# A change to a kernel

A Trainium2 kernel in raw Bass for eight cores. Each change is traced through the code before it is run; then its result is given, and at the end why.

## The inputs

From the reference program:

~~~python
kernel_name = 'mk_adaln_d1_jaxref_1024_5c5384'
~~~

The reference program's inputs, by name, type and shape, before any split over the cores:

~~~text
L0_attn_x: float32 [8, 4096, 1024]
L0_attn_W_qkv: float32 [1024, 3072]
L0_attn_b_qkv: float32 [3072]
L0_attn_ln_w: float32 [1024]
L0_attn_ln_b: float32 [1024]
L0_ffn_router_w: float32 [1024, 4]
L0_ffn_router_b: float32 [4]
L0_ffn_load_balancer: float32 [4]
L0_ffn_sw_w1: float32 [1024, 4096]
L0_ffn_sw_w3: float32 [1024, 4096]
L0_ffn_sw_w2: float32 [4096, 1024]
L0_ffn_me_eq_w: float32 [1024, 1024]
L0_ffn_me_eq_b: float32 [1024]
L0_ffn_me_wv: float32 [1024, 1024]
L0_ffn_me_bv: float32 [1024]
L0_ffn_me_wo: float32 [1024, 1024]
L0_ffn_me_bo: float32 [1024]
L0_ffn_me_c1w: float32 [1024, 2048]
L0_ffn_me_c1b: float32 [2048]
L0_ffn_me_c2w: float32 [2048, 1024]
L0_ffn_me_c2b: float32 [1024]
L0_ffn_ce_syn_w: float32 [1024, 1024]
L0_ffn_ce_syn_b: float32 [1024]
L0_ffn_ce_wv: float32 [1024, 1024]
L0_ffn_ce_bv: float32 [1024]
L0_ffn_ce_wo: float32 [1024, 1024]
L0_ffn_ce_bo: float32 [1024]
L0_ffn_ce_n1g: float32 [1024]
L0_ffn_ce_n1b: float32 [1024]
L0_ffn_ce_f1w: float32 [1024, 2048]
L0_ffn_ce_f1b: float32 [2048]
L0_ffn_ce_f2w: float32 [2048, 1024]
L0_ffn_ce_f2b: float32 [1024]
L0_ffn_ce_n2g: float32 [1024]
L0_ffn_ce_n2b: float32 [1024]
L0_ffn_ce_gen_w: float32 [1024, 1024]
L0_ffn_ce_gen_b: float32 [1024]
L0_ffn_ml_w1: float32 [1024, 4096]
L0_ffn_ml_b1: float32 [4096]
L0_ffn_ml_w2: float32 [4096, 1024]
L0_ffn_ml_b2: float32 [1024]
L0_c: float32 [8, 1024]
L0_wmod: float32 [1024, 6144]
~~~

## The kernel

This version passes the check below. Parts that the changes do not touch are left out, as marked.

~~~python
import contextlib
import itertools
import numpy as np
import ml_dtypes
import concourse.bass as bass
import concourse.mybir as mybir
from concourse.bass_utils import run_bass_kernel_spmd
F32 = mybir.dt.float32
BF16 = mybir.dt.bfloat16
AF = mybir.ActivationFunctionType
ALU = mybir.AluOpType
B, T, D = 8, 4096, 1024
# ... lines 13 to 25 left out
V_MLB1 = 23
# ... lines 27 to 33 stand in the diff
        self.value = {}
        self.counting = True
    def sig(self, sem, key=None, by=1):
        self.now[sem] = self.now.get(sem, 0) + by
        if key is not None:
            self.value[sem, key] = self.now[sem]
        return by
    def at(self, sem, key):
        return self.value.get((sem, key), 1) if self.counting else self.value[sem, key]
    def rewind(self):
        self.now = {}
# ... lines 45 to 57 left out
def build_nc():
# ... lines 59 to 65 left out
    for nm, n in SLOTS.items():
        dt_in(nm, [n, 128, SLOT])
    for nm in WHOLE:
# ... lines 69 to 85 left out
    def sbt(name, shape, dtype=F32):
        return es.enter_context(nc.sbuf_tensor(name, shape, dtype))
    with es:
# ... lines 89 to 95 left out
        hA = sbt("hA", [128, 8, 512], BF16)
        sT = sbt("sT", [128, 1536], BF16)
        xb = sbt("xb", [128, 4, 512], BF16)
        sq = sbt("sq", [128, 4, 512], BF16)
        var = sbt("var", [128, 2, 512])
# ... lines 101 to 104 left out
        stmp = sbt("stmp", [128, 4, 512], BF16)
# ... lines 106 to 110 left out
        sums = sbt("sums", [128, 128], BF16)
# ... lines 112 to 132 left out
        P = [es.enter_context(nc.psum_tensor(f"p{i}", [128, 512], F32)) for i in range(8)]
# ... lines 134 to 138 left out
        S = {n: es.enter_context(nc.semaphore(n)) for n in names}
        C = Counts()
        acc = accs[:, :].rearrange("p (fc t) -> p fc t", t=1024)
        hbuf = hbufs[:, :].rearrange("p (fc t) -> p fc t", t=1024)
        u = us[:, :].rearrange("p (k t) -> p k t", t=1024)
        xh = xzs[:, :].rearrange("p (fc t) -> p fc t", t=512)
# ... lines 145 to 152 left out
        kT, synL, mwo = matrix(acc16[:, 0:8192]), matrix(acc16[:, 8192:16384]), matrix(acc16[:, 8192:16384])
        cwv, e1t = matrix(us[:, 0:8192]), matrix(us[:, 0:8192])
        f1t, e2t = matrix(us[:, 8192:16384]), matrix(us[:, 8192:16384])
        mwv = matrix(hbufs[:, :])
        whole = {"kT": kT, "cwv": cwv, "synL": synL, "mwv": mwv, "mwo": mwo}
        image = {"m0": images(hbufs[:, :], 4), "m2": images(acc16[:, 0:8192], 4),
                 "m1": images(acc16[:, 0:16384], 8)}
        ckc, b2c, t1c, t1m, t2m, bqk = [bcol[:, i, :] for i in range(6)]
        c0c = bcol[:, 6, 0:1]
# ... lines 162 to 168 stand in the diff
            o = (ringpos.get(key, 0) % NSLOT) * SLOT
# ... lines 170 to 188 left out
        def tensor(t):
            turn = {"F": 0, "A": 0}
            frees = {}
            def claim(i, key):
                bank_of[key] = i
                if i in frees:
                    sem, k = frees[i]
                    t.wait_ge(S[sem], C.at(sem, k))
                return P[i]
# ... lines 198 to 221 left out
            def group(p, lhs, rhs, key, n=8, cols=slice(0, 512)):
# ... lines 223 to 252 stand in the diff
                                if i % 2 == 0:
                                    w = weights((hh, "m0", i // 2), 256)
# ... lines 255 to 265 left out
                            group(take("A", key, "dve"),
                                  lambda k: hA[:, k, tt * 128:(tt + 1) * 128],
                                  lambda k: held[k // 4][:, k % 4, :], key)
# ... lines 269 to 275 stand in the diff
                            for tt in range(4):
                                for k in range(8):
                                    m = t.matmul(p[:, tt:tt + 1],
# ... lines 279 to 286 stand in the diff
                            key = (hh, "s", j)
                            t.wait_ge(S["act"], C.at("act", (hh, "k", 7)))
                            group(take("A", key, "dve"),
# ... lines 290 to 297 stand in the diff
                            p = take("A", key, "act")
                            js = [j for j in (2, 5, 3, 4, 1, 0) if j in key_tiles(hh)]
                            for j in js:
                                lo, hi = span_of(j)
                                n = (hi - lo + 1) * 128
                                m = t.matmul(p[:, lo * 128:(hi + 1) * 128],
                                             vring[:, ring6(hh, j - 2), dc * 128:(dc + 1) * 128],
# ... lines 305 to 324 stand in the diff
                    if mc % 2 == 0:
# ... lines 326 to 332 left out
            def product(nm, lhs, rhs_of, blocks, work, steps, extra=None, by_parts=False):
                count = 0
                ringed = isinstance(rhs_of, str)
                for j in blocks:
                    if by_parts:
                        part_weight("kT", 0)
                    if ringed:
                        rhs = [weights((0, rhs_of, 2 * j + kh), 512) for kh in range(2)]
                    for m in range(8):
                        if by_parts and m % 2 == 0 and m:
                            part_weight("kT", m // 2)
                        key = (nm, j, m)
                        p = take("F", key, "act")
                        for k in range(8):
                            r = rhs[k // 4][:, k % 4, :] if ringed else rhs_of[:, k, half(j)]
                            mt = t.matmul(p[:], lhs[:, k, m * 128:(m + 1) * 128], r, start=k == 0,
                                          stop=k == 7 and extra is None)
                        if extra is not None:
                            for c in range(4):
                                mt = t.matmul(p[:, c * 128:(c + 1) * 128],
                                              extra[:, j * 4 + c, m * 128:(m + 1) * 128],
                                              identb[:], start=False, stop=c == 3)
                        mt.then_inc(S["mm"], C.sig("mm", key))
                        if count < steps:
                            next(work)
                            if (nm, 8 * j + m) in TWICE:
                                next(work)
                            count += 1
                    if ringed and rhs_of in COLUMN_OF:
                        nm_of, src = COLUMN_OF[rhs_of]
                        column((nm_of, j),
                               lambda m: [rhs[k // 4][:, k % 4, m * 128:(m + 1) * 128]
                                          for k in range(8)], src, 4)
                    if ringed:
                        release((0, rhs_of, 2 * j))
                        release((0, rhs_of, 2 * j + 1))
# ... lines 369 to 397 left out
            def run(work, steps):
                for s in range(steps):
# ... lines 400 to 411 stand in the diff
            column("t1c", of_whole(cwv), "bs", 8)
            key_constant()
            bias_rows()
            t.wait_ge(S["act"], C.at("act", ("f1t", 1, 7)))
            product("m2", f1t, "cwo", range(1), a, 6, synL)
# ... lines 417 to 423 stand in the diff
            product("e1t", mwv, "eqT", range(1, 2), a, 8)
            modulation(32, 40)
# ... lines 426 to 437 stand in the diff
                if q + 1 < NQ:
# ... lines 439 to 505 left out
                def project(nm, nchunks, rhs, evac, first, between):
                    for c in range(nchunks):
                        if c % 2 == 0:
                            w = weights((q, nm, first + c // 2), 256)
                        off = (c % 2) * 128
                        for n in range(2):
                            key = (q, nm, first // 8, c, n)
                            group(take("F", key, evac), lambda k: w[:, k, off:off + 128],
                                  lambda k: rhs[:, k, half(n)], key)
# ... lines 515 to 546 stand in the diff
                project("f1", 16, z, "act", 0, nothing)
                for fc in range(8):
                    w = weights((q, "f2", fc), 128)
                    for n in range(2):
                        key = (q, "f2", 0, fc, n)
                        p = take("F", key, "dve")
                        for k in range(16):
# ... lines 554 to 556 left out
                            m = t.matmul(p[:], w[:, k, :], u[:, k, half(n)], start=k == 0,
# ... lines 558 to 565 stand in the diff
                out_stage("ml2", 0, ("act", "ml1"))
                project("ml1", 16, hbuf, "act", 8, nothing)
# ... lines 568 to 570 left out
        def scalar(s):
            def sig(key):
                return C.sig("act", key)
            def rstd_of(key, n):
                s.wait_ge(S["dve"], C.at("dve", key + ("var",)))
                s.activation(var[:, n, :], var[:, n, :], AF.Ln, bias=epsc[:, 0:1]).then_inc(
                    S["act"], sig(key + ("ln",)))
                s.wait_ge(S["act"], C.at("act", key + ("ln",)))
                s.activation(rstd[:, n, :], var[:, n, :], AF.Exp, scale=-0.5).then_inc(
                    S["act"], sig(key + ("rstd",)))
            def attention(hh):
                for st in range(STEPS):
# ... lines 583 to 613 stand in the diff
                                             P[bank_of[hh, "k", i]][
                                                 :, first * 128:(first + cnt) * 128].rearrange(
# ... lines 616 to 655 stand in the diff
                                         bias=modc[:, 24 + fc:25 + fc],
# ... lines 657 to 659 left out
            def product(nm, blocks, work, steps, image_of=None):
                count = 0
                for j in blocks:
                    for m in range(8):
                        key = (nm, j, m)
                        s.wait_ge(S["mm"], C.at("mm", key))
                        p = P[bank_of[key]][:]
                        if image_of is None:
                            out = image[nm][:, 2 * j:2 * j + 2, m, :]
                            p = p.rearrange("p (i n) -> p i n", n=256)
                        else:
                            out = image_of[:, m, half(j)]
                        s.activation(out, p, AF.Copy).then_inc(S["act"], sig(key))
                        if count < steps:
                            next(work)
                            if (nm, 8 * j + m) in TWICE:
                                next(work)
                            count += 1
            def store_images(nm, n, flat):
                s.wait_ge(S["act"], C.at("act", (nm, n // 2 - 1, 7)))
                s.dma_start(out=fused_sc[nm].rearrange("i p n -> p i n"),
                            in_=flat.rearrange("p (i n) -> p i n", i=n)).then_inc(S[nm + "st"], 16)
            def run(work, steps):
                for st in range(steps):
                    next(work)
# ... lines 685 to 689 left out
            s.wait_ge(S["const"], C.at("const", "all"))
# ... lines 691 to 713 stand in the diff
                S["act"], sig(("gate", 1)))
            def ffn(q):
# ... lines 716 to 718 left out
                def router(k):
# ... lines 720 to 723 left out
                    if 14 <= k <= 21:
# ... lines 725 to 729 left out
                        s.activation(grow[:, e, half(n)], P[bank_of[key]][:], AF.Copy).then_inc(
                            S["act"], sig(key))
                def evac(key, out, func, bias):
                    s.wait_ge(S["mm"], C.at("mm", key))
                    s.activation(out, P[bank_of[key]][:], func, bias=bias).then_inc(
                        S["act"], sig(key))
# ... lines 736 to 742 stand in the diff
                                         AF.Copy).then_inc(S["act"], sig((q, nm, n, "mb")))
                        if c == 3:
                            rstd_of((q, nm, n), n)
                for part in range(2):
                    for c in range(16):
                        for n in range(2):
# ... lines 749 to 754 left out
                            s.activation(stmp[:, i % 4, :], P[bank_of[key]][:], AF.Silu).then_inc(
# ... lines 756 to 793 left out
        def vector(v):
            def done(key):
                v.wait_ge(S["dve"], C.at("dve", key))
            def sig(key):
                return C.sig("dve", key)
            def attention(hh):
                def normalise(nm, pair, out):
                    if pair == 0:
                        v.wait_ge(S["act"], C.at("act", (hh, nm, "rstd")))
                    for fc in (2 * pair, 2 * pair + 1):
                        if fc >= 4:
                            v.wait_ge(S["act"], C.at("act", (hh, out, fc - 4)))
                        v.tensor_tensor(xb[:, fc % 4, :], xh[:, fc, :], P[6][:],
                                        ALU.subtract).then_inc(S["dve"], sig((hh, nm, "sub", fc)))
                    for fc in (2 * pair, 2 * pair + 1):
                        done((hh, nm, "sub", fc))
                        v.tensor_mul(xb[:, fc % 4, :], xb[:, fc % 4, :], rstd[:, 0, :]).then_inc(
                            S["dve"], sig((hh, nm, "mul", fc)))
                def variance(nm, after):
# ... lines 813 to 818 stand in the diff
                        if s == 0 and hh:
# ... lines 820 to 845 stand in the diff
                            n, o = (hi - lo + 1) * 128, (lo - (j - 2)) * 128
                            v.wait_ge(S["mm"], C.at("mm", (hh, "s", j)))
                            slot = ring6(hh, j - 2)
                            v.scalar_tensor_tensor(sT[:, S_AT[j]:S_AT[j] + n],
                                                   P[bank_of[hh, "s", j]][:, 0:n],
# ... lines 851 to 867 stand in the diff
                        if fc >= 3:
                            done((hh, "x1", fc - 3))
                        v.tensor_tensor(tmp, hA[:, fc, :], meanb[:, 0, :], ALU.subtract).then_inc(
# ... lines 871 to 875 left out
                        done((hh, "x1 mul", fc))
                        v.scalar_tensor_tensor(xh[:, fc, :], tmp,
# ... lines 878 to 887 stand in the diff
                v.tensor_copy(hl[:, :, 0], src).then_inc(S["dve"], sig(("high", nm)))
                done(("high", nm))
                v.tensor_tensor(hl[:, :, 1], src, hl[:, :, 0], ALU.subtract).then_inc(
                    S["dve"], sig(("hl", nm)))
            def column(key, out, first, nout):
# ... lines 893 to 896 left out
                else:
                    v.tensor_tensor(out, ps[:, 0:2 * nout:2], first, ALU.add).then_inc(
# ... lines 899 to 919 left out
            def run(work, steps):
                for s in range(steps):
                    next(work)
            v.memset(epsc[:], EPS).then_inc(S["dve"], sig("eps"))
            v.wait_ge(S["const"], C.at("const", "all"))
            v.tensor_scalar(sums[:], ones[:], RINV, None, ALU.mult).then_inc(S["dve"], sig("sums"))
            high_low("bk", vecs[:, V_BK, :])
# ... lines 927 to 933 stand in the diff
# ... lines 934 to 936 left out
            done("bqk")
# ... lines 938 to 944 stand in the diff
            column("wkb", bcol[:, 7, :], None, 8)
            done("wkb")
# ... lines 947 to 951 left out
            v.tensor_copy(c0c, P[bank_of["c0"]][:, 0:1]).then_inc(S["dve"], sig("c0"))
            v.wait_ge(S["mm"], C.at("mm", "rb"))
            v.tensor_copy(rbl[:], P[bank_of["rb"]][:, 0:4]).then_inc(S["dve"], sig("rb"))
            for h in range(2):
                v.wait_ge(S["mm"], C.at("mm", ("bv", h)))
                v.tensor_copy(bvrows[:, half(h)], P[bank_of["bv", h]][:]).then_inc(
# ... lines 958 to 963 left out
            v.tensor_tensor(b2c, b2c, vecs[:, V_SYNB, :], ALU.add).then_inc(S["dve"], sig("b2 all"))
# ... lines 965 to 968 left out
# ... lines 969 to 975 stand in the diff
# ... lines 976 to 978 left out
            done("cb")
# ... lines 980 to 995 stand in the diff
# ... lines 996 to 1000 left out
                def add_waiting():
                    key, g, fc, n = waiting.pop()
                    done(key)
                    v.scalar_tensor_tensor(acc[:, fc, half(n)], gtmp[:, g, :],
                                           dcols[:, DC_GB + fc:DC_GB + fc + 1], acc[:, fc, half(n)],
                                           ALU.mult, ALU.add).then_inc(
# ... lines 1007 to 1045 left out
                def two(out, a, b, op, key):
# ... lines 1047 to 1097 left out
                            v.tensor_tensor(var[:, n, :], P[bank_of[q, nm, n, "meansq"]][:],
                                            var[:, n, :], ALU.subtract).then_inc(
                                S["dve"], sig((q, nm, n, "var")))
# ... lines 1101 to 1121 left out
                for part in range(2):
                    for c in range(16):
                        for n in range(2):
# ... lines 1125 to 1128 left out
                            v.tensor_mul(u[:, c, half(n)], stmp[:, i % 4, :],
                                         P[bank_of[q, "u3", part, c, n]][:]).then_inc(
# ... lines 1131 to 1134 left out
                            next(work, None)
# ... lines 1136 to 1148 stand in the diff
                        if fc >= 2:
                            done((q, "n1", "pair", fc // 2 - 1, n))
                        v.tensor_mul(sq[:, 2 * n + fc % 2, :], z[:, fc, half(n)],
                                     z[:, fc, half(n)]).then_inc(
                            S["dve"], sig((q, "n1", "sq", fc, n)))
# ... lines 1154 to 1160 stand in the diff
                for fc in range(8):
                    for n in range(2):
                        key = (q, "f2", 0, fc, n)
                        v.wait_ge(S["mm"], C.at("mm", key))
                        v.scalar_tensor_tensor(z[:, fc, half(n)], P[bank_of[key]][:],
                                               vecs[:, V_F2B, fc:fc + 1], z[:, fc, half(n)],
                                               ALU.add, ALU.add).then_inc(S["dve"], sig(key))
# ... lines 1168 to 1174 stand in the diff
                    for n in range(2):
# ... lines 1176 to 1285 left out
def _host_inputs(inputs):
# ... lines 1287 to 1309 left out
    shared = dict(
        wmod=_columns(inputs["L0_wmod"], 8, 256),
        qT=_columns(wqkv[:, 0:1024].T, 4, 512), kT=_columns(wqkv[:, 1024:2048].T, 8, 256),
        wv=_columns(wqkv[:, 2048:3072], 4, 512),
        cwv=whole(f["ce_wv"]),
        synL=_columns(f["ce_syn_w"].T, 8, 512), cwo=_columns(f["ce_wo"], 4, 512),
# ... lines 1316 to 1342 left out
~~~

## The check

Each version is built for the chip and then run in the instruction-level simulator with its race detector on. The run must end, and the outputs must be finite and agree with the reference within bounds. A version can fail by a data race, a semaphore race, a deadlock, NaN or inf, wrong values, a read of memory that it has not written, or a refusal by the build. The simulator fills memory that was never written with NaN and refuses most reads of bytes that still belong to an earlier tile.

## Change 1, to the kernel above

~~~diff
--- before.py
+++ after.py
@@ -27,7 +27,9 @@
 DC_CAPL, DC_CBPL, DC_GA, DC_GB, DC_GW, DC_GB2 = 0, 8, 16, 24, 32, 40
 NSLOT = 8
 SLOT = 2048
-STEPS = 48
+STEPS = 42
+TREE = [0, 1, 1, 2, 1, 2, 2, 3]
+FOLD = {1: [(0, 1)], 3: [(1, 2), (0, 1)], 5: [(1, 2)], 7: [(2, 3), (1, 2), (0, 1)]}
 class Counts:
     def __init__(self):
         self.now = {}
@@ -162,7 +164,8 @@
         BHL = {"bk": 0, "bq": 1, "bqk": 2, "bs": 3, "t1c": 4, "be": 5, "t1m": 6, "t2m": 7}
         def half(n):
             return slice(n * 512, (n + 1) * 512)
-        TWICE = {("m1", i) for i in (18, 19, 28, 29, 30, 31)}
+        PROJ = [0, 3, 6, 9, 12, 14, 16]
+        TWICE = {("m1", i) for i in (17, 28, 30, 31)}
         loads, ringpos = [], {}
         bank_of = {}
         def wview(key, n):
@@ -223,30 +226,24 @@
                 for k in range(n):
                     m = t.matmul(p[:, cols], lhs(k), rhs(k), start=k == 0, stop=k == n - 1)
                 m.then_inc(S["mm"], C.sig("mm", key))
-            def stat(key, i, n, mean_rhs, sq_rhs, bm, bq):
-                if i == 0:
-                    claim(bm, key + ("mean",))
-                    claim(bq, key + ("meansq",))
-                if mean_rhs is not None:
-                    t.matmul(P[bm][:], sums[:], mean_rhs[0], start=i == 0, stop=mean_rhs[1])
-                t.matmul(P[bq][:], sums[:], sq_rhs, start=i == 0, stop=i == n - 1).then_inc(
-                    S["mm"], C.sig("mm", key + ("stat", i)))
+            def stat(key, bm, bq, mean, square):
+                claim(bm, key + ("mean",))
+                claim(bq, key + ("meansq",))
+                t.matmul(P[bm][:], sums[:], mean, start=True, stop=True)
+                t.matmul(P[bq][:], sums[:], square, start=True, stop=True).then_inc(
+                    S["mm"], C.sig("mm", key + ("stat",)))
+            def half_stat(hh, nm):
+                t.wait_ge(S["dve"], C.at("dve", (hh, nm, "folded")))
+                stat((hh, nm), 6, 7, xb[:, 0, :], sq[:, 0, :])
+                frees[6] = ("act", (hh, nm, "mb")) if nm == "lna" else ("dve", (hh, nm, "sub", 7))
+                frees[7] = ("dve", (hh, nm, "var"))
             def attention(hh):
                 held = {}
                 for s in range(STEPS):
-                    if 1 <= s <= 4:
-                        for fc in (2 * s - 2, 2 * s - 1):
-                            t.wait_ge(S["act"], C.at("act", (hh, "ln1", "sq", fc)))
-                            pair = None
-                            if fc % 2 == 0:
-                                t.wait_ge(S["dve"], C.at("dve", (hh, "ln1", "xb", fc // 2)))
-                                pair = xb[:, fc // 2, :], fc == 6
-                            stat((hh, "ln1"), fc, 8, pair, sq[:, fc % 4, :], 6, 7)
-                        if s == 4:
-                            frees[6] = ("dve", (hh, "ln1", "sub", 7))
-                            frees[7] = ("dve", (hh, "ln1", "var"))
-                    if 13 <= s <= 16:
-                        for i in range(4 * (s - 13), 4 * (s - 13) + 4):
+                    if s == 4:
+                        half_stat(hh, "ln1")
+                    if 10 <= s <= 15:
+                        for i in range(PROJ[s - 10], PROJ[s - 9]):
                             if i == 0:
                                 t.wait_ge(S["act"], C.at("act", (hh, "h1", 7)))
                             if i < 8:
@@ -269,7 +266,7 @@
                             if tt == 3:
                                 release((hh, "wv", 2 * dv))
                                 release((hh, "wv", 2 * dv + 1))
-                        if s == 16:
+                        if s == 15:
                             key = (hh, "keyb")
                             t.wait_ge(S["dve"], C.at("dve", "wkb16"))
                             p = take("A", key, "dve")
@@ -279,8 +276,8 @@
                                                  hA[:, k, tt * 128:(tt + 1) * 128],
                                                  wkb[:, k:k + 1], start=k == 0, stop=k == 7)
                             m.then_inc(S["mm"], C.sig("mm", key))
-                    if 17 <= s <= 19:
-                        for j in (2 * s - 34, 2 * s - 33):
+                    if 16 <= s <= 18:
+                        for j in (2 * s - 32, 2 * s - 31):
                             if j not in key_tiles(hh):
                                 continue
                             lo, hi = span_of(j)
@@ -290,8 +287,8 @@
                                   lambda k: kring[:, ring6(hh, j - 2), k, :],
                                   lambda k: hA[:, k, lo * 128:(hi + 1) * 128], key,
                                   cols=slice(0, (hi - lo + 1) * 128))
-                    if 20 <= s <= 23:
-                        for dc in (2 * s - 40, 2 * s - 39):
+                    if 19 <= s <= 22:
+                        for dc in (2 * s - 38, 2 * s - 37):
                             if dc == 0:
                                 t.wait_ge(S["dve"], C.at("dve", (hh, "s", 5)))
                             key = (hh, "o", dc)
@@ -305,20 +302,10 @@
                                              sT[:, S_AT[j]:S_AT[j] + n],
                                              start=j == js[0], stop=j == js[-1])
                             m.then_inc(S["mm"], C.sig("mm", key))
-                    if 22 <= s <= 25:
-                        for fc in (2 * s - 44, 2 * s - 43):
-                            t.wait_ge(S["dve"], C.at("dve", (hh, "lna", "sq", fc)))
-                            stat((hh, "lna"), fc, 8, (hA[:, fc, :], fc == 7), sq[:, fc % 4, :], 6, 7)
-                        if s == 25:
-                            frees[6] = ("act", (hh, "lna", "mb"))
-                            frees[7] = ("dve", (hh, "lna", "var"))
-                    if 31 <= s <= 38:
-                        fc = s - 31
-                        t.wait_ge(S["act"], C.at("act", (hh, "ln2", "sq", fc)))
-                        stat((hh, "ln2"), fc, 8, (xb[:, fc % 4, :], fc == 7), sq[:, fc % 4, :], 6, 7)
-                        if fc == 7:
-                            frees[6] = ("dve", (hh, "ln2", "sub", 7))
-                            frees[7] = ("dve", (hh, "ln2", "var"))
+                    if s == 24:
+                        half_stat(hh, "lna")
+                    if s == 35:
+                        half_stat(hh, "ln2")
                     yield
             def modulation(first, last):
                 for mc in range(first, last):
@@ -400,12 +387,12 @@
                     next(work)
             a = itertools.chain(attention(0), attention(1))
             product("m0", kT, "qT", range(1), a, 0, None, True)
-            product("m0", kT, "qT", range(1, 2), a, 8)
+            product("m0", kT, "qT", range(1, 2), a, 5)
             whole_weight("cwv")
             part_weight("synL", 0)
             product("f1t", cwv, synL, range(1), a, 0)
             part_weight("synL", 1)
-            product("f1t", cwv, synL, range(1, 2), a, 1)
+            product("f1t", cwv, synL, range(1, 2), a, 2)
             t.wait_ge(S["act"], C.at("act", "silc"))
             modulation(0, 16)
             column("wkb", of_whole(kT), "bq", 8)
@@ -417,7 +404,7 @@
             ahead("mwv")
             product("m2", f1t, "cwo", range(1, 2), a, 8, synL)
             modulation(16, 24)
-            run(a, 4)
+            run(a, 3)
             whole_weight("mwv")
             product("e1t", mwv, "eqT", range(1), a, 8)
             modulation(24, 32)
@@ -426,12 +413,11 @@
             column("t1m", of_whole(mwv), "be", 8)
             whole_weight("mwo")
             t.wait_ge(S["act"], C.at("act", ("e1t", 1, 7)))
-            product("e2t", mwo, e1t, range(1), a, 5)
-            product("e2t", mwo, e1t, range(1, 2), a, 8)
+            product("e2t", mwo, e1t, range(1), a, 2)
+            product("e2t", mwo, e1t, range(1, 2), a, 6)
             column("t2m", of_whole(mwo), "t1m", 8)
             t.wait_ge(S["act"], C.at("act", ("e2t", 1, 7)))
             product("m1", e2t, "c1", range(4), a, 32)
-            run(a, 2)
             modulation(40, 48)
             def ffn(q):
                 work = iter(())
@@ -515,32 +501,26 @@
                         if c % 2 == 1:
                             release((q, nm, first + c // 2))
                         between(c)
-                def norm_stat(nm, p):
+                def norm_stat(nm):
                     for n in range(2):
-                        t.wait_ge(S["dve"], C.at("dve", (q, nm, "pair", p, n)))
+                        t.wait_ge(S["dve"], C.at("dve", (q, nm, "folded", n)))
                         bm, bq = (6, 7) if n == 0 else (4, 5)
-                        stat((q, nm, n), p, 4, (xb[:, n, :], p == 3), xb[:, 2 + n, :], bm, bq)
-                        if p == 3:
-                            frees[bm] = ("act", (q, nm, n, "mb"))
-                            frees[bq] = ("dve", (q, nm, n, "var"))
+                        stat((q, nm, n), bm, bq, xb[:, n, :], xb[:, 2 + n, :])
+                        frees[bm] = ("act", (q, nm, n, "mb"))
+                        frees[bq] = ("dve", (q, nm, n, "var"))
                 for part in range(2):
                     e0_hidden(part)
                     out_stage("w2", part, ("dve", "u"))
                 for left in work:
                     pass
-                def stats_behind(nm):
-                    def between(c):
-                        if c in (2, 4, 6):
-                            norm_stat(nm, c // 2 - 1)
-                    return between
                 def last_stat(nm):
                     def between(c):
                         if c == 0:
-                            norm_stat(nm, 3)
+                            norm_stat(nm)
                     return between
                 def nothing(c):
                     return None
-                project("m2", 8, hbuf, "act", 0, stats_behind("n1"))
+                project("m2", 8, hbuf, "act", 0, nothing)
                 project("m1", 16, hbuf, "act", 0, last_stat("n1"))
                 out_stage("c2", 0, ("act", "m1"))
                 t.wait_ge(S["dve"], C.at("dve", (q, "n1", "out", 7, 1)))
@@ -558,8 +538,6 @@
                                          stop=k == 15)
                         m.then_inc(S["mm"], C.sig("mm", key))
                     release((q, "f2", fc))
-                    if fc in (2, 4, 6):
-                        norm_stat("n2", fc // 2 - 1)
                 project("ml1", 16, hbuf, "act", 0, last_stat("n2"))
                 t.wait_ge(S["dve"], C.at("dve", (q, "n2", "out", 7, 1)))
                 project("gen", 8, z, "dve", 0, nothing)
@@ -583,31 +561,31 @@
                     if st <= 3:
                         s.wait_ge(S[f"xload{st}"], 16 * (hh + 1))
                         for fc in (2 * st, 2 * st + 1):
-                            if fc >= 4:
-                                s.wait_ge(S["mm"], C.at("mm", (hh, "ln1", "stat", fc - 4)))
-                            s.activation(sq[:, fc % 4, :], xh[:, fc, :], AF.Square).then_inc(
+                            if fc in (2, 4, 6):
+                                s.wait_ge(S["dve"], C.at("dve", (hh, "ln1", "sq fold", fc - 1)))
+                            s.activation(sq[:, TREE[fc], :], xh[:, fc, :], AF.Square).then_inc(
                                 S["act"], sig((hh, "ln1", "sq", fc)))
-                    if st == 5:
-                        s.wait_ge(S["mm"], C.at("mm", (hh, "ln1", "stat", 7)))
+                    if st == 4:
+                        s.wait_ge(S["mm"], C.at("mm", (hh, "ln1", "stat")))
                         s.activation(var[:, 0, :], P[6][:], AF.Square).then_inc(
                             S["act"], sig((hh, "ln1", "msq")))
-                    if st == 7:
+                    if st == 5:
                         rstd_of((hh, "ln1"), 0)
-                    if 9 <= st <= 12:
-                        if st == 9 and hh == 0:
+                    if 6 <= st <= 9:
+                        if st == 6 and hh == 0:
                             s.wait_ge(S["dve"], C.at("dve", "ca"))
-                        if st == 9 and hh:
+                        if st == 6 and hh:
                             s.wait_ge(S["h2st"], 16 * (hh if hh == 1 else hh - 1))
-                        for fc in (2 * st - 18, 2 * st - 17):
+                        for fc in (2 * st - 12, 2 * st - 11):
                             s.wait_ge(S["dve"], C.at("dve", (hh, "ln1", "mul", fc)))
                             s.activation(hA[:, fc, :], xb[:, fc % 4, :], AF.Identity,
                                          bias=modc[:, fc:fc + 1],
                                          scale=dcols[:, DC_CAPL + fc:DC_CAPL + fc + 1]).then_inc(
                                 S["act"], sig((hh, "h1", fc)))
-                    if 13 <= st <= 14:
-                        if st == 13 and hh == 0:
+                    if 10 <= st <= 12:
+                        if st == 10 and hh == 0:
                             s.wait_ge(S["dve"], C.at("dve", ("ck", 1)))
-                        for i in range(4 * (st - 13), 4 * (st - 13) + 4):
+                        for i in range(PROJ[st - 10], min(8, PROJ[st - 9])):
                             s.wait_ge(S["mm"], C.at("mm", (hh, "k", i)))
                             for first, cnt, slot in segments(hh):
                                 s.activation(kring[:, slot:slot + cnt, i, :],
@@ -616,40 +594,40 @@
                                                  "p (s t) -> p s t", t=128),
                                              AF.Identity, bias=ckc[:, i:i + 1]).then_inc(
                                     S["act"], sig((hh, "k", i)))
-                    if 20 <= st <= 23:
-                        for dc in (2 * st - 40, 2 * st - 39):
+                    if 19 <= st <= 22:
+                        for dc in (2 * st - 38, 2 * st - 37):
                             s.wait_ge(S["mm"], C.at("mm", (hh, "o", dc)))
                             s.activation(hA[:, dc, :], P[bank_of[hh, "o", dc]][:], AF.Copy).then_inc(
                                 S["act"], sig((hh, "o", dc)))
-                    if st == 26:
-                        s.wait_ge(S["mm"], C.at("mm", (hh, "lna", "stat", 7)))
+                    if st == 24:
+                        s.wait_ge(S["mm"], C.at("mm", (hh, "lna", "stat")))
                         s.activation(var[:, 0, :], P[6][:], AF.Square).then_inc(
                             S["act"], sig((hh, "lna", "msq")))
                         s.activation(meanb[:, 0, :], P[6][:], AF.Copy).then_inc(
                             S["act"], sig((hh, "lna", "mb")))
-                    if st == 28:
+                    if st == 25:
                         rstd_of((hh, "lna"), 0)
-                    if 30 <= st <= 37:
-                        fc = st - 30
+                    if 26 <= st <= 33:
+                        fc = st - 26
                         s.wait_ge(S["dve"], C.at("dve", (hh, "x1", fc)))
-                        if fc >= 4:
-                            s.wait_ge(S["mm"], C.at("mm", (hh, "ln2", "stat", fc - 4)))
-                        s.activation(xb[:, fc % 4, :], xh[:, fc, :], AF.Copy).then_inc(
+                        if fc in (2, 4, 6):
+                            s.wait_ge(S["dve"], C.at("dve", (hh, "ln2", "sq fold", fc - 1)))
+                        s.activation(xb[:, TREE[fc], :], xh[:, fc, :], AF.Copy).then_inc(
                             S["act"], sig((hh, "ln2", "xb", fc)))
-                        s.activation(sq[:, fc % 4, :], xh[:, fc, :], AF.Square).then_inc(
+                        s.activation(sq[:, TREE[fc], :], xh[:, fc, :], AF.Square).then_inc(
                             S["act"], sig((hh, "ln2", "sq", fc)))
-                    if st == 39:
-                        s.wait_ge(S["mm"], C.at("mm", (hh, "ln2", "stat", 7)))
+                    if st == 35:
+                        s.wait_ge(S["mm"], C.at("mm", (hh, "ln2", "stat")))
                         s.activation(var[:, 0, :], P[6][:], AF.Square).then_inc(
                             S["act"], sig((hh, "ln2", "msq")))
-                    if st == 41:
+                    if st == 36:
                         rstd_of((hh, "ln2"), 0)
-                    if st == 43 and hh == 0:
+                    if st == 37 and hh == 0:
                         s.wait_ge(S["dve"], C.at("dve", "cb"))
-                    if st == 43 and hh == 1:
+                    if st == 37 and hh == 1:
                         s.wait_ge(S["mm"], C.at("mm", "t1m"))
-                    if 43 <= st <= 46:
-                        for fc in (2 * st - 86, 2 * st - 85):
+                    if 37 <= st <= 40:
+                        for fc in (2 * st - 74, 2 * st - 73):
                             s.wait_ge(S["dve"], C.at("dve", (hh, "ln2", "mul", fc)))
                             out = hbuf[:, fc, half(1)] if hh == 1 else hA[:, fc, :]
                             s.activation(out, xb[:, fc % 4, :], AF.Identity,
@@ -691,23 +669,22 @@
             s.activation(silc[:], cfm[:], AF.Silu).then_inc(S["act"], sig("silc"))
             a = itertools.chain(attention(0), attention(1))
             product("m0", range(1), a, 0)
-            product("m0", range(1, 2), a, 8)
+            product("m0", range(1, 2), a, 5)
             store_images("m0", 4, hbufs[:, :])
             product("f1t", range(1), a, 0, f1t)
-            product("f1t", range(1, 2), a, 1, f1t)
+            product("f1t", range(1, 2), a, 2, f1t)
             product("m2", range(1), a, 6)
             product("m2", range(1, 2), a, 8)
             store_images("m2", 4, acc16[:, 0:8192])
             s.wait_ge(S["dve"], C.at("dve", ("mod", 23)))
             s.activation(gsign[:, 1, :], modc[:, 16:24], AF.Abs).then_inc(
                 S["act"], sig(("gate", 0)))
-            run(a, 4)
+            run(a, 3)
             product("e1t", range(2), a, 16, e1t)
-            product("e2t", range(1), a, 5, e2t)
-            product("e2t", range(1, 2), a, 8, e2t)
+            product("e2t", range(1), a, 2, e2t)
+            product("e2t", range(1, 2), a, 6, e2t)
             s.wait_ge(S["m2st"], 16)
             product("m1", range(4), a, 32)
-            run(a, 2)
             store_images("m1", 8, acc16[:, 0:16384])
             s.wait_ge(S["dve"], C.at("dve", ("mod", 47)))
             s.activation(gsign[:, 3, :], modc[:, 40:48], AF.Abs).then_inc(
@@ -736,7 +713,7 @@
                 def norm(nm, c):
                     for n in range(2):
                         if c == 1:
-                            s.wait_ge(S["mm"], C.at("mm", (q, nm, n, "stat", 3)))
+                            s.wait_ge(S["mm"], C.at("mm", (q, nm, n, "stat")))
                             s.activation(var[:, n, :], P[bank_of[q, nm, n, "mean"]][:],
                                          AF.Square).then_inc(S["act"], sig((q, nm, n, "msq")))
                             s.activation(meanb[:, n, :], P[bank_of[q, nm, n, "mean"]][:],
@@ -813,6 +790,16 @@
                     v.wait_ge(S["act"], C.at("act", (hh, nm, after)))
                     v.tensor_tensor(var[:, 0, :], P[7][:], var[:, 0, :], ALU.subtract).then_inc(
                         S["dve"], sig((hh, nm, "var")))
+                def fold(nm, buf, what, fc):
+                    for to, other in FOLD[fc]:
+                        v.tensor_tensor(buf[:, to, :], buf[:, to, :], buf[:, other, :],
+                                        ALU.add).then_inc(S["dve"], sig((hh, nm, what, fc)))
+                        done((hh, nm, what, fc))
+                def fold_squares(nm, fc):
+                    v.wait_ge(S["act"], C.at("act", (hh, nm, "sq", fc)))
+                    fold(nm, sq, "sq fold", fc)
+                    if fc == 7:
+                        C.value["dve", (hh, nm, "folded")] = C.now["dve"]
                 for s in range(STEPS):
                     if s <= 3:
                         v.wait_ge(S[f"xload{s}"], 16 * (hh + 1))
@@ -820,26 +807,35 @@
                             v.wait_ge(S["act"], C.at("act", (hh - 1, "h2", 7)))
                         v.tensor_tensor(xb[:, s, :], xh[:, 2 * s, :], xh[:, 2 * s + 1, :],
                                         ALU.add).then_inc(S["dve"], sig((hh, "ln1", "xb", s)))
-                    if s == 6:
+                        if s in (1, 3):
+                            done((hh, "ln1", "xb", s))
+                            v.tensor_tensor(xb[:, s - 1, :], xb[:, s - 1, :], xb[:, s, :],
+                                            ALU.add).then_inc(S["dve"], sig((hh, "ln1", "xb2", s)))
+                        if s == 3:
+                            done((hh, "ln1", "xb2", s))
+                            v.tensor_tensor(xb[:, 0, :], xb[:, 0, :], xb[:, 2, :],
+                                            ALU.add).then_inc(S["dve"], sig((hh, "ln1", "xb4")))
+                        fold_squares("ln1", 2 * s + 1)
+                    if s == 4:
                         variance("ln1", "msq")
-                    if 8 <= s <= 11:
-                        normalise("ln1", s - 8, "h1")
-                    if 15 <= s <= 16:
-                        for i in range(4 * (s - 15), 4 * (s - 15) + 4):
+                    if 6 <= s <= 9:
+                        normalise("ln1", s - 6, "h1")
+                    if 12 <= s <= 15:
+                        for i in range(max(0, PROJ[s - 10] - 8), PROJ[s - 9] - 8):
                             dv, tt = i // 4, i % 4
                             v.wait_ge(S["mm"], C.at("mm", (hh, "v", i)))
                             v.tensor_add(vring[:, ring6(hh, tt), half(dv)],
                                          P[bank_of[hh, "v", i]][:], bvrows[:, half(dv)]).then_inc(
                                 S["dve"], sig((hh, "v", i)))
-                    if s == 16:
+                    if s == 15:
                         v.wait_ge(S["mm"], C.at("mm", (hh, "keyb")))
                         for first, cnt, slot in segments(hh):
                             v.tensor_scalar(keyb[:, slot:slot + cnt],
                                             P[bank_of[hh, "keyb"]][:, first:first + cnt], c0c, None,
                                             ALU.add).then_inc(S["dve"], sig((hh, "keyb")))
-                    if 17 <= s <= 19:
+                    if 16 <= s <= 18:
                         done((hh, "keyb"))
-                        for j in (2 * s - 34, 2 * s - 33):
+                        for j in (2 * s - 32, 2 * s - 31):
                             if j not in key_tiles(hh):
                                 continue
                             lo, hi = span_of(j)
@@ -851,17 +847,29 @@
                                                    keyb[:, slot:slot + 1], mask[:, o:o + n],
                                                    ALU.add, ALU.mult).then_inc(
                                 S["dve"], sig((hh, "s", j)))
-                    if 21 <= s <= 24:
-                        for fc in (2 * s - 42, 2 * s - 41):
+                    if 20 <= s <= 23:
+                        two = (2 * s - 40, 2 * s - 39)
+                        for fc in two:
                             v.wait_ge(S["act"], C.at("act", (hh, "o", fc)))
-                            if fc >= 4:
-                                v.wait_ge(S["mm"], C.at("mm", (hh, "lna", "stat", fc - 4)))
-                            v.tensor_mul(sq[:, fc % 4, :], hA[:, fc, :], hA[:, fc, :]).then_inc(
+                            v.tensor_mul(sq[:, TREE[fc], :], hA[:, fc, :], hA[:, fc, :]).then_inc(
                                 S["dve"], sig((hh, "lna", "sq", fc)))
-                    if s == 27:
+                        to = TREE[two[0]]
+                        v.tensor_tensor(xb[:, to, :], hA[:, two[0], :], hA[:, two[1], :],
+                                        ALU.add).then_inc(S["dve"], sig((hh, "lna", "xb", two[1])))
+                        done((hh, "lna", "sq", two[1]))
+                        fold("lna", sq, "sq fold", two[1])
+                        done((hh, "lna", "xb", two[1]))
+                        for to, other in FOLD[two[1]][1:]:
+                            v.tensor_tensor(xb[:, to, :], xb[:, to, :], xb[:, other, :],
+                                            ALU.add).then_inc(
+                                S["dve"], sig((hh, "lna", "xb fold", two[1])))
+                            done((hh, "lna", "xb fold", two[1]))
+                        if s == 23:
+                            C.value["dve", (hh, "lna", "folded")] = C.now["dve"]
+                    if s == 24:
                         variance("lna", "mb")
-                    if 29 <= s <= 36:
-                        fc = s - 29
+                    if 26 <= s <= 33:
+                        fc = s - 26
                         if fc == 0:
                             v.wait_ge(S["act"], C.at("act", (hh, "lna", "rstd")))
                         tmp = sT[:, (fc % 3) * 512:(fc % 3 + 1) * 512]
@@ -878,10 +886,15 @@
                                                dcols[:, DC_GB2 + fc:DC_GB2 + fc + 1], xh[:, fc, :],
                                                ALU.add, ALU.add).then_inc(
                             S["dve"], sig((hh, "x1", fc)))
-                    if s == 40:
+                    if s in (28, 30, 32, 34):
+                        fc = s - 27
+                        v.wait_ge(S["act"], C.at("act", (hh, "ln2", "xb", fc)))
+                        fold("ln2", xb, "xb fold", fc)
+                        fold_squares("ln2", fc)
+                    if s == 35:
                         variance("ln2", "msq")
-                    if 42 <= s <= 45:
-                        normalise("ln2", s - 42, "h2")
+                    if 37 <= s <= 40:
+                        normalise("ln2", s - 37, "h2")
                     yield
             def high_low(nm, src):
                 hl = bhl[:, BHL[nm]]
@@ -927,7 +940,7 @@
             high_low("bq", vecs[:, V_BQ, :])
             a = itertools.chain(attention(0), attention(1))
             column(("ck", 0), ckc[:, 0:4], None, 4)
-            run(a, 8)
+            run(a, 5)
             column(("ck", 1), ckc[:, 4:8], None, 4)
             v.tensor_mul(bqk, vecs[:, V_BQ, :], vecs[:, V_BK, :]).then_inc(S["dve"], sig("bqk"))
             v.tensor_copy(rrbf, rrow).then_inc(S["dve"], sig("rrbf"))
@@ -938,7 +951,7 @@
             high_low("bqk", bqk)
             high_low("bs", vecs[:, V_SYNB, :])
             high_low("be", vecs[:, V_EQB, :])
-            run(a, 1)
+            run(a, 2)
             modulation(0, 16)
             v.tensor_scalar_add(dcols[:, DC_CAPL:DC_CAPL + 8], modc[:, 8:16], 1.0).then_inc(
                 S["dve"], sig("ca"))
@@ -969,7 +982,7 @@
             v.tensor_mul(dcols[:, DC_GB2:DC_GB2 + 8], dcols[:, DC_GA:DC_GA + 8],
                          vecs[:, V_LNB, :]).then_inc(S["dve"], sig("gates"))
             done("gates")
-            run(a, 4)
+            run(a, 3)
             run(a, 8)
             modulation(24, 32)
             run(a, 8)
@@ -980,16 +993,15 @@
             column("t1m", t1m, vecs[:, V_MEBV, :], 8)
             done("t1m")
             high_low("t1m", t1m)
-            run(a, 5)
-            run(a, 8)
+            run(a, 2)
+            run(a, 6)
             column("t2m", t2m, vecs[:, V_MEBO, :], 8)
             done("t2m")
             high_low("t2m", t2m)
             for j in range(4):
-                run(a, (8, 8, 10, 12)[j])
+                run(a, (8, 8, 9, 11)[j])
                 column(("b1", j), b1c[:, 4 * j:4 * j + 4],
                        vecs[:, V_C1B0 + j // 2, 4 * (j % 2):4 * (j % 2) + 4], 4)
-            run(a, 2)
             modulation(40, 48)
             gate_column(1, 40, DC_GB)
             def ffn(q):
@@ -1136,13 +1148,25 @@
                     out_stage("w2", part, 0, None)
                 for left in work:
                     pass
-                def pair(nm, p, n):
-                    if p:
-                        v.wait_ge(S["mm"], C.at("mm", (q, nm, n, "stat", p - 1)))
-                    v.tensor_tensor(xb[:, n, :], z[:, 2 * p, half(n)], z[:, 2 * p + 1, half(n)],
-                                    ALU.add).then_inc(S["dve"], sig((q, nm, "pair sum", p, n)))
-                    v.tensor_tensor(xb[:, 2 + n, :], sq[:, 2 * n, :], sq[:, 2 * n + 1, :],
-                                    ALU.add).then_inc(S["dve"], sig((q, nm, "pair", p, n)))
+                def pair(nm, p):
+                    for n in range(2):
+                        out = stmp[:, n, :] if p else xb[:, n, :]
+                        v.tensor_tensor(out, z[:, 2 * p, half(n)], z[:, 2 * p + 1, half(n)],
+                                        ALU.add).then_inc(S["dve"], sig((q, nm, "pair sum", p, n)))
+                        out = sq[:, 2 * n, :] if p else xb[:, 2 + n, :]
+                        v.tensor_tensor(out, sq[:, 2 * n, :], sq[:, 2 * n + 1, :],
+                                        ALU.add).then_inc(S["dve"], sig((q, nm, "pair", p, n)))
+                    if p == 0:
+                        return
+                    for n in range(2):
+                        done((q, nm, "pair sum", p, n))
+                        v.tensor_tensor(xb[:, n, :], xb[:, n, :], stmp[:, n, :],
+                                        ALU.add).then_inc(S["dve"], sig((q, nm, "sum", p, n)))
+                        done((q, nm, "pair", p, n))
+                        v.tensor_tensor(xb[:, 2 + n, :], xb[:, 2 + n, :], sq[:, 2 * n, :],
+                                        ALU.add).then_inc(S["dve"], sig((q, nm, "pair", p, n)))
+                        if p == 3:
+                            C.value["dve", (q, nm, "folded", n)] = C.now["dve"]
                 for fc in range(8):
                     for n in range(2):
                         v.wait_ge(S["act"], C.at("act", (q, "m2", 0, fc, n)))
@@ -1154,7 +1178,7 @@
                     if fc % 2:
                         for n in range(2):
                             done((q, "n1", "sq", fc, n))
-                            pair("n1", fc // 2, n)
+                        pair("n1", fc // 2)
                 for c in range(16):
                     norm("n1", c, V_N1G, V_N1B)
                 out_stage("c2", 0, 1, V_C2B)
@@ -1168,7 +1192,7 @@
                     if fc % 2:
                         for n in range(2):
                             v.wait_ge(S["act"], C.at("act", (q, "n2", "sq", fc, n)))
-                            pair("n2", fc // 2, n)
+                        pair("n2", fc // 2)
                 for c in range(16):
                     norm("n2", c, V_N2G, V_N2B)
                 for fc in range(8):
~~~

### Trace

1. The diff, in order.
- `STEPS` goes from 48 to 42; `TREE` and `FOLD` are new.
- `PROJ` is new; `TWICE` drops from six entries to four.
- Tensor: `stat` becomes one matmul pair per norm on banks 6/7 (4/5 as well in `ffn`), and the attention steps are renumbered.
- Tensor step budgets: `m0` 8→5, `f1t` 1→2, `run` 4→3, `e2t` 5/8→2/6, final `run(a, 2)` removed.
- `norm_stat` runs once, behind the first chunk of `m1` or `ml1`.
- Scalar: `sq`/`xb` slots follow `TREE`, steps are renumbered, budgets change alike.
- Vector: folds in `sq`/`xb`, "folded" keys, new `run` counts, and `pair` using `stmp` and `sq` in place.

2. Do the budgets add up? Two halves need 2·42 = 84 steps.
- Tensor: 5+2+6+8+3+8+8+2+6+32+4 = 84.
- Scalar: 5+2+6+8+3+16+2+6+36 = 84.
- Vector, printed: 5, 2, 3, 8, 8, 2, 6, then 8+8+9+11 = 36, which is 70. The `m2` steps (14) fall in left-out lines. `TWICE` index 17 is j=2, and 28, 30, 31 are j=3, so 9 and 11 match.

The totals agree.

3. Does the tree lose a term? fc 0,1 go to slots 0,1 and fold into 0. fc 2,3 go to slots 1,2 and fold (1,2),(0,1). fc 4,5 go to 1,2 and fold to 1. fc 6,7 go to 2,3 and fold (2,3),(1,2),(0,1). Slot 0 ends with all eight. The scalar rewrite of slot 1 at fc=2 waits on `"sq fold", fc - 1`, and so do fc=4 and fc=6. fc=3, 5 and 7 follow those waits on the same queue. Slots are not overwritten early.

4. Can a key signed twice trap the Vector queue on its own later increment? `fold` signs `(hh, nm, what, fc)` several times and calls `done` after each. `sig` stores `self.value[sem, key] = self.now[sem]` every time, so the `done` just behind it reads the count just stored. The same holds for `done((q, nm, "pair", p, n))` in `pair`. Another engine wants the last count; "folded" is set from `C.now["dve"]` after the last fold. For ln1 that lies behind `"xb4"`, since `fold_squares` comes last in step 3. No self-wait here.

5. Is ln2's `xb` protected? Of the folds, Scalar's writes of `xb[:, TREE[fc], :]` wait on "sq fold" only. Vector calls `fold("ln2", xb, ...)` before `fold_squares`, so the later count covers both. Vector folds fc=1 at s=28, needing scalar st=27. Scalar st=28 needs `x1` 2, issued earlier in Vector step 28, and that fold. At fc=7, Vector s=34 needs scalar st=33. No cycle.

6. Is `stmp` free in `pair`? The printed scalar writer is the Silu in the part/c/n loop, read by Vector's own `tensor_mul`. Vector writes `stmp[:, n, :]` later on its own queue. The next p's rewrite in n1 stands behind `done((q, "n1", "pair", fc // 2 - 1, n))`, whose final count is past the sum. The n2 squares' scalar wait is left out; nothing printed there contradicts the order.

7. Moved waits: which steps hold a wait on something outside the attention work? Scalar has `if st == 6 and hh == 0: s.wait_ge(S["dve"], C.at("dve", "ca"))`; the old text had it at `st == 9`. Old scalar budgets before `m2` were 8 + 1 = 9 steps, numbered 0..8, so the old step 9 fell inside `m2`. New budgets are 5 + 2 = 7 steps, numbered 0..6, so the new step 6 falls inside `f1t`.

8. The scalar queue by hand. `product("m0", range(1, 2), a, 5)` runs steps 0 to 4. `product("f1t", range(1, 2), a, 2, f1t)` then evacuates m=0 and runs step 5 (`rstd_of`), and evacuates m=1 and runs step 6. Step 6 begins with the wait on "ca". Evacuations of (f1t,1,2) to (f1t,1,7) stand behind it on the scalar queue, which the Trainium skill's page on PSUM calls strict FIFO.

9. Who supplies "ca"? Vector: `run(a, 2)`, then `modulation(0, 16)`, then `v.tensor_scalar_add(dcols[:, DC_CAPL...], modc[:, 8:16], 1.0)` signs "ca". Its `run(a, 2)` reaches step 6, `normalise("ln1", 0, "h1")`, which needs only the scalar rstd of step 5 and passes. Its `modulation` consumes columns that Tensor computes in `modulation(0, 16)`. On Tensor that call comes after `product("f1t", cwv, synL, range(1, 2), a, 2)` and the wait on "silc".

10. Can Tensor finish all eight f1t groups with only m=0 and m=1 evacuated? Each group calls `take("F", key, "act")`, and `claim` waits on `frees[i]`. The F ring's definition is left out, but printed lines bound it. In the passing `ffn`, `norm_stat` accumulated in banks 6,7 and 4,5 from c=2 of `project("m2", ...)` until c=0 of `m1`, while that project's F groups kept cycling. A ring containing 4 to 7 would have written into the open sums. So F in that phase has at most banks 0..3, and the same `take("F", ...)` serves here.

11. With four banks, m=2, 3, 4, 5 fill the ring, since m=0 and m=1 are evacuated and earlier groups too. m=6 needs the bank of m=2, whose release is `("act", (f1t,1,2))`. That evacuation is behind scalar's wait on "ca". A smaller ring blocks sooner. Tensor's own step 6 does nothing and cannot help.

12. The cycle: scalar waits on "ca" from Vector. Vector's "ca" waits on the modulation matmuls. Tensor's modulation waits behind f1t m=6. That waits on the scalar evacuation of m=2. No edge depends on timing. Only a ring of six banks would let m=2..7 all issue, and step 10 speaks against it.

13. Remaining places. The `"cb"` wait at step 37 of half 0: steps done before `m2` are 7, then 6+8 = 21, +3 = 24, +8 = 32 after the first `e1t`, so 37 comes inside the second `e1t`, behind `modulation(24, 32)` on Tensor. "cb" is signed in left-out lines ending just before `column("t1m", ...)`, with `done("cb")` printed there, so it cannot be closed further. `("ck", 1)` at step 10 falls in `m2`, after both columns; closed.

14. Weighing: arithmetic, slots and keys hold up. The renumbered "ca" wait slipped ahead of the work that feeds it, and the stop comes early in set-up, before any output could be wrong, on every schedule. The remaining doubt is the left-out ring definition. The forecast is a deadlock.

Verdict before the run: it deadlocks (chance of passing: 8 in 100).

### Result

The version deadlocked.

~~~text
DeadlockException: Deadlock detected!
simulate(): machine quiescent with 5 timeline(s) still parked — deadlock:
  Core 0: PE waits for ACT, ACT waits for DVE, DVE waits for PE.
  Core 0: PE is stuck at I-394 (EventSemaphore, just before kernel.py:335): act (Sem101) is 38 and must be >= 41. ACT I-22835 (Activation, kernel.py:581) would add 1, but comes 2 instructions after I-22833, where ACT is stuck; 1624 more instructions would add to it.
  Core 0: ACT is stuck at I-22833 (EventSemaphore, just before kernel.py:581): dve (Sem102) is 39 and must be >= 56. DVE I-26373 (TensorCopy, kernel.py:918) would add 1, but comes 1 instruction after I-26372, where DVE is stuck; 2961 more instructions would add to it.
  Core 0: DVE is stuck at I-26372 (EventSemaphore, just before kernel.py:918): mm (Sem100) is 33 and must be >= 36. PE I-402 (Matmult, kernel.py:335) would add 1, but comes 8 instructions after I-394, where PE is stuck; 2008 more instructions would add to it.
  Core 0: PL is stuck at I-33086 (EventSemaphore, just before kernel.py:1232): mm (Sem100) is 33 and must be >= 37. PE I-402 (Matmult, kernel.py:335) would add 1, but comes 8 instructions after I-394, where PE is stuck; 2008 more instructions would add to it.
  Core 0: SP is stuck at I-34329 (EventSemaphore, just before kernel.py:1242): dve (Sem102) is 39 and must be >= 174. DVE I-26373 (TensorCopy, kernel.py:918) would add 1, but comes 1 instruction after I-26372, where DVE is stuck; 2961 more instructions would add to it.
~~~

## Trying a fix

Steps 7 to 12 found it: ACT at 39 of 56 on dve waits for "ca", DVE at 33 of 36 on mm, PE at 38 of 41 on act. Step 6 must follow modulation(0, 16). Step 13's "cb" likely needs step 37 after modulation(32, 40), so e2t must start there.

~~~diff
--- before.py
+++ after.py
@@ -393,5 +393,5 @@
             product("f1t", cwv, synL, range(1), a, 0)
             part_weight("synL", 1)
-            product("f1t", cwv, synL, range(1, 2), a, 2)
+            product("f1t", cwv, synL, range(1, 2), a, 1)
             t.wait_ge(S["act"], C.at("act", "silc"))
             modulation(0, 16)
@@ -405,5 +405,5 @@
             product("m2", f1t, "cwo", range(1, 2), a, 8, synL)
             modulation(16, 24)
-            run(a, 3)
+            run(a, 1)
             whole_weight("mwv")
             product("e1t", mwv, "eqT", range(1), a, 8)
@@ -414,5 +414,5 @@
             whole_weight("mwo")
             t.wait_ge(S["act"], C.at("act", ("e1t", 1, 7)))
-            product("e2t", mwo, e1t, range(1), a, 2)
+            product("e2t", mwo, e1t, range(1), a, 5)
             product("e2t", mwo, e1t, range(1, 2), a, 6)
             column("t2m", of_whole(mwo), "t1m", 8)
@@ -673,5 +673,5 @@
             store_images("m0", 4, hbufs[:, :])
             product("f1t", range(1), a, 0, f1t)
-            product("f1t", range(1, 2), a, 2, f1t)
+            product("f1t", range(1, 2), a, 1, f1t)
             product("m2", range(1), a, 6)
             product("m2", range(1, 2), a, 8)
@@ -680,7 +680,7 @@
             s.activation(gsign[:, 1, :], modc[:, 16:24], AF.Abs).then_inc(
                 S["act"], sig(("gate", 0)))
-            run(a, 3)
+            run(a, 1)
             product("e1t", range(2), a, 16, e1t)
-            product("e2t", range(1), a, 2, e2t)
+            product("e2t", range(1), a, 5, e2t)
             product("e2t", range(1, 2), a, 6, e2t)
             s.wait_ge(S["m2st"], 16)
@@ -952,5 +952,5 @@
             high_low("bs", vecs[:, V_SYNB, :])
             high_low("be", vecs[:, V_EQB, :])
-            run(a, 2)
+            run(a, 1)
             modulation(0, 16)
             v.tensor_scalar_add(dcols[:, DC_CAPL:DC_CAPL + 8], modc[:, 8:16], 1.0).then_inc(
@@ -983,5 +983,5 @@
                          vecs[:, V_LNB, :]).then_inc(S["dve"], sig("gates"))
             done("gates")
-            run(a, 3)
+            run(a, 1)
             run(a, 8)
             modulation(24, 32)
@@ -994,5 +994,5 @@
             done("t1m")
             high_low("t1m", t1m)
-            run(a, 2)
+            run(a, 5)
             run(a, 6)
             column("t2m", t2m, vecs[:, V_MEBO, :], 8)
~~~

Steps 0 to 5 now precede "ca", and step 6 opens m2. One step between m2 and e1t ends e1t at 36, so step 37 opens e2t behind "cb". The sum 5+1+14+1+16+5+6+36 stays 84, and the second half keeps its places. The risk lies in left-out DMA order, the vector's m2 counts and races in the folds that the deadlock hid. Chance of passing: 77 in 100.

The patched version passed the check.

The pass confirms that the new step places leave no deadlock, race or wrong value in the simulator; the patched version was not run on a chip. It cures the order and keeps the folds and 42 steps. It gives up one attention step beside `f1t` and two between `m2` and `e1t`. Moving step 37 rests on left-out lines that likely sign "cb", and no run tested that part alone. The try's "must" is likely stricter than the printed lines ask: with `f1t` at 1 and `run(a, 2)`, 6 + 14 + 2 = 22 steps precede `e1t`, so it would hold steps 22 to 37, and ACT's wait for "cb" would stand behind all of its evacuations. DVE's step 37 needs no h2 from ACT, and step 38 would already stand behind "cb".

## Why change 1 failed

Queues in a ring, here ACT, DVE and PE, cannot pass if each waits for work that stands behind the next one's wait. That ScalarE's queue is strict FIFO comes from the Trainium skill's page on PSUM; the waits come from the code. Before the change, step 9 fell in `m2`, behind `modulation(0, 16)`, and step 43 opened `e2t`, since 9 + 14 + 4 + 16 = 43. A chip would hang on the same waits.

A second deadlock is likely, but no run showed it. Left as it was, step 37 waits for "cb" inside the second `e1t`. DVE's step 39 runs `normalise("ln2", 2, "h2")`, which waits for h2 0, and ACT writes that only behind "cb". DVE seems to sign "cb" in left-out lines after the `run(a, 8)` that holds step 39. The rule is the same: a signer must not have to finish a step that needs its own later signal.

The trace in hindsight. Steps 7 to 12 decided it and hold. The recounted budgets (84, 84, 70 printed on Vector) and the step numbers stand.

Step 10 inferred "at most banks 0..3" because the ring's definition is left out. The message settles it: m=6 waits for the count that m=2's evacuation gives, so four banks rotate. Step 9 did not see the body of `modulation` on Vector; the gap from 39 to 56 fits 16 modulation signals plus "ca".

Step 13 placed step 37 in the second `e1t` and left "cb" open. It could have gone on to DVE's step 39, which needs h2 0. The pass of the patched version, which moved both waits at once, does not show whether the first alone would have left a deadlock.

To carry over. When steps of a generator interleaved with other work are renumbered or rebudgeted, recompute on each queue which step lands in which product, and check for every wait on outside work that neither its producer nor anything its producer needs stands behind that wait.
